# A change to a kernel

A Trainium2 kernel in raw Bass. Each change is traced through the code before it is run; then its result is given, and at the end why.

## The inputs

The reference program's inputs, by name, type and shape:

~~~text
L0_attn_hidden: float32 [16, 256, 128]
L0_attn_W_ctrl: float32 [128, 864]
L0_attn_b_ctrl: float32 [864]
L0_attn_W_block: float32 [64, 2, 2]
L0_attn_qconv_w: float32 [128, 4]
L0_attn_kconv_w: float32 [128, 4]
L0_attn_vconv_w: float32 [128, 4]
L0_attn_rms_m_w: float32 [8]
L0_attn_rms_v_w: float32 [128]
L0_attn_W_out: float32 [256, 128]
L0_attn_b_out: float32 [128]
L0_ffn_w_gate: float32 [352, 128]
L0_ffn_w_up: float32 [352, 128]
L0_ffn_w_down: float32 [128, 352]
~~~

## The kernel

This version passes the check below. Parts that the changes do not touch are left out, as marked.

~~~python
import concourse.bass as bass
from concourse import mybir
from contextlib import ExitStack
NB, NT, D = 16, 256, 128
NH, HD = 16, 8
F = 352
TAPS = 4
CT = 32
EARLY = 10
NC = NT // CT
NM = CT // 2
NTOK = NB * CT
NG = NTOK // 128
QB = 16
HH = 8
LO = D // HH
NZ = 6
# ... lines 18 to 23 stand in the diff
    ALU, ACT, AX = mybir.AluOpType, mybir.ActivationFunctionType, mybir.AxisListType
    MUL, ADD, SUB = ALU.mult, ALU.add, ALU.subtract
    with ExitStack() as ctx:
        def sb(name, shape):
            return ctx.enter_context(nc.sbuf_tensor(name, shape, fp32))
        def bank(name):
            return ctx.enter_context(nc.psum_tensor(name, [128, 512], fp32))
# ... lines 31 to 34 left out
        ident = sb("ident", [128, 128])
# ... lines 36 to 52 left out
        w_os = sb("w_os", [128, 2, 128])
        bog_row = sb("bog_row", [1, 128])
        bout_row = sb("bout_row", [1, 128])
        NWQ = 6 * 128 + F
        HID = [sb(f"HID{p}", [128, NG * F]) for p in range(2)]
        HM = sb("HM", [128, NG * F])
        wq_src = HID[1][:, 0:NWQ]
        PQ = sb("PQ", [128, 2, NM, 128])
# ... lines 61 to 66 left out
        w_dn = sb("w_dn", [128, 3, 128])
        X = sb("X", [128, NG, 128])
        XR = sb("XR", [128, NG, 128])
        XN = [sb(f"XN{p}", [128, NG, 128]) for p in range(2)]
# ... lines 71 to 73 left out
        XH, XM = sb("XH", [128, 512]), sb("XM", [128, 512])
        xq_s = sb("xq_s", [128, 4, 512 // QB])
        XQT = sb("XQT", [128, 512])
        SG = [sb(f"SG{i}", [128, F]) for i in range(2)]
        h_s = sb("h_s", [128, 4, NG * F // QB])
        HQT = [sb(f"HQT{i}", [128, 3, 128]) for i in range(2)]
        GT = [sb(f"GT{p}", [128, 512]) for p in range(2)]
        GL = sb("GL", [128, 512])
        GG = sb("GG", [128, 512])
        V2, SM = sb("V2", [128, 512]), sb("SM", [128, 512])
        v_s = sb("v_s", [128, 2, NG])
        XNT = [sb(f"XNT{p}", [128, NB, CT]) for p in range(2)]
# ... lines 86 to 89 left out
        OC = sb("OC", [128, 2, NTOK])
        VSQ = V2
        LB = [sb(f"LB{p}", [128, LO, NZ, CT]) for p in range(2)]
# ... lines 93 to 126 stand in the diff
        x_in, xr_in, z_st, ro_st, oc_in, out_st = (sem(n) for n in (
            "x_loaded", "residual_loaded", "z_stored", "reads_stored", "outs_loaded", "out_stored"))
        lb_qkv, lb_in = two("relaid_qkv_loaded"), two("relaid_rest_loaded")
# ... lines 130 to 137 stand in the diff
        def num(ch):
            return 2 * ch[0] + ch[1]
        def move(ch, d):
            return ch[0] + (ch[1] + d) // 2, (ch[1] + d) % 2
        def past(value):
            return not isinstance(value, int) or value > 0
        def counts(eng, *values):
            return [x if isinstance(x, int) else eng.snap(eng.to_reg(x)) for x in values]
# ... lines 146 to 148 left out
        def run_chunks(eng, before, body, after):
# ... lines 150 to 155 left out
            for c in (NC - 2, NC - 1):
                body((c // 2, c % 2), c)
# ... lines 158 to 163 stand in the diff
            return ap.unsqueeze(axis).broadcast_to(shape)
# ... lines 165 to 173 left out
        def even(t, n):
            return t[:, :, n, 0:CT:2]
        def odd(t, n):
# ... lines 177 to 187 stand in the diff
            if past(NM * (c - 1)):
# ... lines 189 to 207 stand in the diff
            st = s["prepb"]
            tt(GA[p][:, :, :], a0, a1, MUL).then_inc(st, 1)
# ... lines 210 to 231 stand in the diff
                steps = steps_of(sp, ch)
                (n_out_ready,) = counts(sp, num(ch) + 1)
                sp.wait_ge(s["out_ready"], n_out_ready)
# ... lines 235 to 244 left out
            def store_rest(ch):
# ... lines 246 to 258 left out
                sp.dma_start(zscr[p, 1].rearrange("b c n t -> c n b t"),
# ... lines 260 to 266 stand in the diff
                if past(n_vec):
                    sp.wait_ge(s["vec"], n_vec)
                if past(n_prepb):
# ... lines 270 to 272 left out
            def load_rest(ch):
# ... lines 274 to 279 left out
                sp.dma_start(LB[p][:, :, 3:6, :].rearrange("q l n t -> q l (n t)"),
# ... lines 281 to 289 stand in the diff
                if past(n_vsq):
                    sp.wait_ge(s["vsq"], n_vsq)
                sp.dma_start(OC[:, 1, :].rearrange("c (b t) -> c b t", t=CT),
# ... lines 293 to 355 left out
        def _(pool):
# ... lines 357 to 381 left out
            def h_round(ch):
                c = num(ch)
                quant_round(HID[ch[1]][:, :], HM[:, :], s["qhd"], 6 * c + 6, s["qhp"], 4 * c)
                g.tensor_tensor(HID[ch[1]][:, :].rearrange("q (n b) -> q n b", b=QB), HID[ch[1]][:, :].rearrange("q (n b) -> q n b", b=QB),
                                bcast(h_s[:, 1, :], 2, QB), MUL).then_inc(s["qhp"], 1)
            def state_slot(p, m):
# ... lines 388 to 401 stand in the diff
                pool.wait_ge(s["state"], NM * c + NM)
                if past(2 * c):
                    pool.wait_ge(s["rd_red"], 2 * c)
# ... lines 405 to 447 left out
                g.tensor_tensor(Z[:, 5, :], RET[:, :], CAND[:, :], MUL).then_inc(s["rc_done"], 1)
# ... lines 449 to 452 left out
                g.tensor_tensor(Z[:, 3:5, :], Z[:, 3:5, :], bcast(UPD[:, :], 1, 2), MUL).then_inc(s["rotated"], 1)
# ... lines 454 to 465 left out
                g.tensor_tensor(SM[:, :], SM[:, :], GG[:, :], MUL).then_inc(s["outsum"], 1)
# ... lines 467 to 469 left out
            def before():
                g.memset(wq_src[:, 0:768], 0.0).then_inc(cst, 1)
                g.memset(ident[:, :], 0.0).then_inc(cst, 1)
                g.memset(ones_row[:, :], 1.0).then_inc(cst, 1)
                g.memset(ones_col[:, :], 1.0).then_inc(cst, 1)
                g.memset(eps[:, 0:1], 1e-5).then_inc(cst, 1)
# ... lines 476 to 484 stand in the diff
                g.affine_select(out=ident[:, :], in_=ident[:, :], compare_op=ALU.not_equal, fill=1.0, base=0,
                                pattern=[[-1, 128]], channel_multiplier=1).then_inc(cst, 1)
# ... lines 487 to 498 left out
            def body(ch, c):
                nxt, nxt2, prv, prv2 = move(ch, 1), move(ch, 2), move(ch, -1), move(ch, -2)
# ... lines 501 to 543 left out
        def _(act):
# ... lines 545 to 605 left out
            def evac_gates(ch):
# ... lines 607 to 619 left out
                a.activation(AB[:, :], PJ[1][0:32, :], ACT.Sigmoid, bias=b_all[0:32, 6:7]).then_inc(s["pj_evac"], 1)
            def out_gate(ch):
                (k, p), c = ch, num(ch)
# ... lines 623 to 629 stand in the diff
                if past(c):
                    act.wait_ge(s["ss_ready"], c)
                if past(c - 2):
                    act.wait_ge(s["rms_sum"], c - 2)
                a.activation(SQ[:, :, :], LB[p][:, :, 0:2, :].rearrange("q l n t -> q l (n t)"), ACT.Square)\
                    .then_inc(s["sq_ready"], 1)
# ... lines 636 to 643 stand in the diff
                act.wait_ge(z_st, 16 * c)
                for f in range(2):
                    act.wait_ge(s["pj_done"], 10 * c + 9 + f)
                    a.activation(Z[:, 3 + f, :], PJ[f][:, :], ACT.Copy).then_inc(s["f_evac"], 1)
            def copy_xqt(ch):
                c = num(ch)
# ... lines 650 to 656 stand in the diff
                if past(NG * c + t - 1):
                    act.wait_ge(s["hmul"], NG * c + t - 1)
                a.activation(SG[t % 2][:, :], GATE_B[:, 0:F], ACT.Silu).then_inc(s["sg"], 1)
            def copy_ht(ch, t):
                c = num(ch)
# ... lines 662 to 675 stand in the diff
                if past(6 * c):
                    act.wait_ge(s["reads"], 6 * c)
                a.activation(R[:, 1].rearrange("q m l -> q (m l)"), banks[1], ACT.Copy).then_inc(s["r_odd"], 1)
# ... lines 679 to 700 left out
            def vec_sqrt(ch):
                c = num(ch)
                act.wait_ge(s["fin_v"], c + 1)
                a.activation(v_s[:, 0, :], VV, ACT.Sqrt, bias=eps[:, 2:3]).then_inc(s["vsd"], 1)
            def vec_scale(ch):
                c = num(ch)
# ... lines 707 to 718 stand in the diff
                copy_xnt((0, 0))
# ... lines 720 to 740 left out
                for n in range(2):
# ... lines 742 to 749 stand in the diff
                    sine(nxt)
                    evac_gates(nxt)
                    evac_rotations(nxt)
# ... lines 753 to 755 left out
                if has(c, 1):
                    squares(nxt)
                if has(c, -1):
                    reads_odd(prv)
                if has(c, 2):
                    copy_xnt(nxt2)
                if has(c, 1):
                    norms_sqrt(nxt)
# ... lines 764 to 790 left out
                if has(c, 2):
# ... lines 792 to 797 stand in the diff
                    evac_rotations(nxt2)
                if has(c, -1):
                    for t in range(1, NG):
                        copy_ht(prv, t)
# ... lines 802 to 809 stand in the diff
            def after():
                last, last2 = (NC // 2 - 1, 1), (NC // 2 - 1, 0)
# ... lines 812 to 826 left out
        def _(dve):
# ... lines 828 to 892 left out
                v.tensor_tensor(HID[ch[1]][:, t * F:(t + 1) * F], SG[t % 2][:, :], UP_B[:, 0:F], MUL).then_inc(s["hmul"], 1)
            def inv_norms(ch):
                c = num(ch)
                dve.wait_ge(s["st_ready"], c + 1)
# ... lines 897 to 907 stand in the diff
                dve.wait_ge(s["pj_evac"], 8 * c + 2)
# ... lines 909 to 921 left out
            def vec_inv(ch):
                c = num(ch)
                dve.wait_ge(s["vsd"], c + 1)
                v.reciprocal(v_s[:, 1, :], v_s[:, 0, :]).then_inc(s["vinv"], 1)
            def final_sum(ch):
                c = num(ch)
# ... lines 928 to 934 stand in the diff
                dve.wait_ge(s["gg"], c + 1)
                v.tensor_tensor(SM[:, :], SM[:, :], GG[:, :], MUL).then_inc(s["outsum"], 1)
                dve.wait_ge(xr_in, 64 * c + 64)
                dve.wait_ge(s["outsum"], c + 1)
                v.tensor_tensor(SM[:, :], SM[:, :], XR[:, :, :].rearrange("q g d -> q (g d)"), ADD)\
                    .then_inc(s["out_ready"], 1)
# ... lines 941 to 997 stand in the diff
                ln_inverse((0, 0))
                dve.wait_ge(w_in, 32)
# ... lines 1000 to 1006 stand in the diff
                for j in (2, 1, 0):
                    dve.wait_ge(cact_d, 3 - j)
                    v.tensor_tensor(tap_sum[:, :, j], tap_sum[:, :, j + 1], conv_col[:, :, j], ADD).then_inc(cact_d, 1)
# ... lines 1010 to 1018 left out
                for n in range(2):
                    ins = v.tensor_scalar(w_os[:, n, :], w_o[:, n, :], rms_cols[:, n:n + 1], None, MUL)
# ... lines 1021 to 1038 left out
            def body(ch, c):
# ... lines 1040 to 1044 left out
                def fill(m):
# ... lines 1046 to 1060 left out
                        x_magic(ch)
# ... lines 1062 to 1068 stand in the diff
                            inv_norms(nxt)
# ... lines 1070 to 1077 left out
                    if end and m == 13:
# ... lines 1079 to 1087 stand in the diff
                last, last2 = (NC // 2 - 1, 1), (NC // 2 - 1, 0)
# ... lines 1089 to 1097 left out
        def _(pe):
            mm, tr = nc.tensor.matmul, nc.tensor.transpose
# ... lines 1100 to 1114 left out
            def project(ch, u, col, first=False):
# ... lines 1116 to 1119 left out
                if col < 0:
                    o = PJ[u % 2][:, :].rearrange("q (b t) -> q b t", t=CT)
                    mm(o, w_tap[:, u - 3, TAPS - 1, :], XNT[p][:, :, :], start=True, stop=False)
                    for j in range(TAPS - 1):
# ... lines 1124 to 1126 left out
                        ins = mm(o[:, :, back:], w, XNT[p][:, :, 0:CT - back], start=False, stop=(j == TAPS - 2))
                else:
                    w = 32 if col == W_AB else 128
                    ins = mm(PJ[u % 2][0:w, :].rearrange("q (b t) -> q b t", t=CT), w_all[:, col:col + w],
                             XNT[p][:, :, :], start=True, stop=True)
                ins.then_inc(s["pj_done"], 1)
            def rotate(ch):
                c = num(ch)
                for f in range(2):
                    turn(c, 8 + f)
                    pe.wait_ge(s["sc_ready"], c + 1)
                    mm(PJ[f][:, :], w_rot[:, f].rearrange("q g e -> q (g e)"), YA[:, :], start=True, stop=True)\
                        .then_inc(s["pj_done"], 1)
# ... lines 1140 to 1154 stand in the diff
                o = R_B[x]
                for i in range(HD):
                    pq = PQ[:, x].rearrange("q m (h i j) -> q m h i j", i=HD, j=HD)[:, :, :, i, :]
                    ins = mm(o.rearrange("q (m h j) -> q m h j", h=2, j=HD), ident[:, :], pq, start=(i == 0),
                             stop=(i == HD - 1 and x == 1))
                if x == 0:
                    ins = mm(o, ident[:, :], TD[:, :, :].rearrange("q m l -> q (m l)"), start=False, stop=True)
                ins.then_inc(s["rd_red"], 1)
            def reads_sum_last(ch, x, m0, m1):
                c = num(ch)
                if m0 == 0:
                    pe.wait_ge(s["f_evac"], 2 * NC)
                    pe.wait_ge(s["reads_early"], 1 if x else 3)
                else:
                    pe.wait_ge(s["reads"], 6 * c + (1 if x else 4))
                o = R_LAST[x][:, m0 * LO:m1 * LO]
                for i in range(HD):
                    pq = PQ[:, x, m0:m1].rearrange("q m (h i j) -> q m h i j", i=HD, j=HD)[:, :, :, i, :]
                    ins = mm(o.rearrange("q (m h j) -> q m h j", h=2, j=HD), ident[:, :], pq, start=(i == 0),
                             stop=(i == HD - 1 and x == 1))
                if x == 0:
                    ins = mm(o, ident[:, :], TD[:, m0:m1, :].rearrange("q m l -> q (m l)"), start=False, stop=True)
                if m1 == NM:
                    ins.then_inc(s["rd_red"], 1)
            def sumsq(ch):
# ... lines 1180 to 1185 left out
                for i in range(HD):
                    ins = mm(SS.rearrange("q (h t) -> q h t", h=2), ident[:, :],
# ... lines 1188 to 1190 left out
            def reads_meansq(ch):
# ... lines 1192 to 1195 left out
                for j in range(HD):
                    ins = mm(RM, ident[:, :], RS[:, :].rearrange("q (n j) -> q n j", j=HD)[:, :, j],
                             start=(j == 0), stop=(j == HD - 1))
                ins.then_inc(s["rms_sum"], 1)
            def gate_up(ch, t):
# ... lines 1201 to 1209 left out
                mm(UP_B[:, 0:F], XQT[:, t * 128:(t + 1) * 128], w_gu[:, 1, :], start=True, stop=True)\
                    .then_inc(s["gu"], 1)
            def down(ch, t):
# ... lines 1213 to 1236 stand in the diff
                c, p = num(ch), ch[1]
# ... lines 1238 to 1253 stand in the diff
            def final_vec(ch):
                c = num(ch)
                pe.wait_ge(s["gl"], c + 1)
                pe.wait_ge(s["vsq"], c + 1)
# ... lines 1258 to 1269 stand in the diff
                    if u == 3:
# ... lines 1271 to 1282 left out
                for n in range(2):
                    for t in range(3):
                        w = min(128, F - 128 * t)
                        ins = tr((GATE_B, UP_B)[n][:, 128 * t:128 * t + w],
                                 wq_src[0:w, (3 * n + t) * 128:(3 * n + t + 1) * 128], ident[0:w, 0:w])
# ... lines 1288 to 1294 stand in the diff
                if c == 0:
                    project(nxt, 6, W_UG)
                    project(nxt, 7, W_AB)
                    rotate(nxt)
                    pe.wait_ge(wt_ev, 3)
                if has(c, -1):
                    reads_sum(prv, 1)
                if has(c, 2):
                    transpose_xn(nxt2)
                if has(c, 1):
                    sumsq(nxt)
                transpose_xq(ch)
                if has(c, 2):
                    project(nxt2, *TURNS[0])
# ... lines 1309 to 1320 stand in the diff
                    reads_meansq(prv)
                if has(c, 2):
                    project(nxt2, *TURNS[4])
                if has(c, 2):
                    project(nxt2, *TURNS[5])
                    project(nxt2, *TURNS[6])
                if has(c, 1):
                    out_gate(nxt)
                if c == NC - 1:
                    reads_sum_last(ch, 1, 0, EARLY)
                if has(c, -1):
                    down(prv, 0)
# ... lines 1333 to 1362 left out
    ab = np.array([(off[6] + 2 * hh + hl, off[7] + 2 * hh + hl)[n] for hh in range(HH) for n in range(2) for hl in range(2)])
# ... lines 1364 to 1390 left out
    rscr = nc.dram_tensor("reads_scratch", (2, 2, 128, LO, CT), f).ap()
# ... lines 1392 to 1394 left out
~~~

## The check

Each version is built for the chip and then run in the instruction-level simulator with its race detector on. The run must end, and the outputs must be finite and agree with the reference within bounds. A version can fail by a data race, a semaphore race, a deadlock, NaN or inf, wrong values, a read of memory that it has not written, or a refusal by the build. The simulator fills memory that was never written with NaN and refuses most reads of bytes that still belong to an earlier tile.

## Change 1, to the kernel above

~~~diff
--- before.py
+++ after.py
@@ -18,6 +18,9 @@
 TWO_PI = 6.283185307179586
 ROUND_INT = 12582912.0
 QKV = 3
+VSLOTS = 8
+KPAIRS = 8
+PREP = 15
 def build(nc, hidden, wcols, bcols, conv_rows, conv_cols, wblk, wffn_gate, wffn_up, wffn_down,
           wout, rmsm_col, rmsv_col, b_og, b_out, out, zscr, abscr, rscr):
     fp32, i32 = mybir.dt.float32, mybir.dt.int32
@@ -93,34 +96,35 @@
         ABL = [sb(f"ABL{p}", [128, 4, CT]) for p in range(2)]
         SQ = sb("SQ", [128, LO, 2 * CT])
         sr = sb("sr", [128, 2, 2 * CT])
-        QK = [sb(f"QK{p}", [128, LO, 2, CT]) for p in range(2)]
-        PR = sb("PR", [128, 2, LO, NM])
+        Q = [sb(f"Q{p}", [128, 2, NM, LO]) for p in range(2)]
+        KK = [sb(f"KK{p}", [128, NM, 4, LO]) for p in range(2)]
+        PR = sb("PR", [128, 2, NM, LO])
         CQ = sb("CQ", [128, 2, 2, NM])
         BC = [sb(f"BC{p}", [128, 2, 2, NM]) for p in range(2)]
         GA = [sb(f"GA{p}", [128, 2, NM]) for p in range(2)]
         A1B0 = sb("A1B0", [128, 2, NM])
-        T1, T2 = sb("T1", [128, LO, NM]), sb("T2", [128, LO, NM])
-        KH = [sb(f"KH{p}", [128, NM, 2, LO]) for p in range(2)]
+        T1, T2 = sb("T1", [128, NM, LO]), sb("T2", [128, LO, NM])
         S = sb("S", [128, 2 * NM + 1, 2, HD, HD])
-        MP = sb("MP", [128, 2, LO, HD])
-        PD = sb("PD", [128, 2, 2, HD])
-        DT = [sb(f"DT{p}", [128, NM, 2, LO]) for p in range(2)]
-        OP = sb("OP", [128, 2, 128])
-        OS = sb("OS", [128, 128])
+        MP = sb("MP", [128, 2, 2, HD, HD])
+        DT = [sb(f"DT{p}", [128, NM, LO, 2]) for p in range(2)]
         VP = sb("VP", [128, LO, 3])
         R = sb("R", [128, 2, NM, LO])
         TD = sb("TD", [128, NM, LO])
         RS = SQ[:, :, :].rearrange("q l t -> q (l t)")[:, 0:2 * NM * LO]
         rq = sb("rq", [128, 64])
         RO = [sb(f"RO{p}", [128, LO, CT]) for p in range(2)]
-        VH = [sb(f"VH{p}", [128, HH, 3, CT]) for p in range(2)]
+        VH = [sb(f"VH{p}", [128, HH, 2, CT]) for p in range(2)]
         PJ = [bank("PJ0"), bank("PJ1")]
-        XT_B, GATE_B, UP_B, HT_B, M_B, V_B = (bank(n) for n in ("XT_B", "GATE_B", "UP_B", "HT_B", "M_B", "V_B"))
-        R_B = [XT_B[:, 0:256], HT_B[:, 0:256]]
+        GATE_B, UP_B, T_B, O_B, K_B, D_B = (bank(n) for n in ("GATE_B", "UP_B", "T_B", "O_B", "K_B", "D_B"))
+        R_B = [T_B[:, 256:512], T_B[:, 0:256]]
         R_LAST = [PJ[0][:, 0:256], PJ[1][:, 0:256]]
-        VV = HT_B[:, 400:400 + NG]
+        VV = T_B[:, 400:400 + NG]
         SS = GATE_B[:, F:F + 4 * CT]
-        RM = XT_B[:, 256:256 + 4 * NM]
+        RM = T_B[:, 0:4 * NM]
+        KB = K_B[:, :].rearrange("q (m v l) -> q m v l", v=4, l=LO)
+        OP = D_B[:, 0:256].rearrange("q (x n) -> q x n", x=2)
+        PD = D_B[:, 256:256 + 2 * LO].rearrange("q (l x) -> q l x", x=2)
+        VR = D_B[:, 288:288 + VSLOTS * 3 * HH].rearrange("q (t g f) -> q t g f", g=HH, f=3)
         w_in, wc_in, wf_in, cst, cv, cvd, cact, cact_d, wt_tr, wt_ev = (sem(n) for n in (
             "weights_loaded", "conv_weights_loaded", "ffn_weights_loaded", "consts_set", "weights_ready", "weights_scaled", "weights_rounded", "setup_steps",
             "wt_transposed", "wt_copied"))
@@ -130,8 +134,8 @@
         ab_in, ab_st = two("alpha_beta_loaded"), sem("alpha_beta_stored")
         zq_st, vo_st, ov_in = sem("z_qkv_stored"), sem("vec_stored"), sem("vec_outs_loaded")
         names = ("ln_stats ln_aggr ln_std ln_rstd xn_ready pj_done pj_evac f_evac n_ready f_ready sc_ready "
-                 "rc_done sq_ready ss_ready st_ready ri_ready prepb cq_ready reads_early rotated prod pred delta outer osum state gs "
-                 "vprod vec reads rd_red r_odd rsq rms_sum rms_sd rms_inv vsq fin_m fin_v vsd vinv v2 sm outsum out_ready "
+                 "rc_done sq_ready ss_ready st_ready ri_ready prepb cq_ready reads_early rotated prod pred delta outer decay state gs "
+                 "vprod vec vec_out kb vr_set reads rd_red r_odd rsq rms_sum rms_sd rms_inv vsq fin_m fin_v vsd vinv v2 sm outsum out_ready "
                  "qxd qxp xq_tr xqt gu sg hmul qhd qhp ht_tr ht dn gl gg og gt").split()
         s = {n: sem(n) for n in names}
         block = ctx.enter_context(nc.Block())
@@ -158,6 +162,10 @@
             after()
         def has(c, d):
             return c is None or 0 <= c + d < NC
+        def is_chunk(c, n):
+            return isinstance(c, int) and c == n
+        def sums_bank(c):
+            return GATE_B if is_chunk(c, NC - 2) else UP_B if is_chunk(c, NC - 1) else O_B
         def bcast(ap, axis, n):
             shape = list(ap.shape)
             shape.insert(axis, n)
@@ -177,11 +185,15 @@
             return t[:, :, n, 1:CT:2]
         def heads(ap):
             return ap.rearrange("q (h i) m -> q h i m", i=HD)
+        def heads_m(ap):
+            return ap.rearrange("q m (h i) -> q m h i", i=HD)
         def coef(ap):
             return bcast(ap, 2, HD)
+        def coef_m(ap):
+            return bcast(ap.rearrange("q h m -> q m h"), 3, HD)
         def prepb_norm(eng, tt, ch):
             c, p = num(ch), ch[1]
-            base = 14 * c
+            base = PREP * c
             eng.wait_ge(s["ri_ready"], c + 1)
             if past(base):
                 eng.wait_ge(s["prepb"], base)
@@ -189,19 +201,20 @@
                 eng.wait_ge(s["state"], NM * (c - 1))
             if past(6 * (c - 2) + 4):
                 eng.wait_ge(s["reads"], 6 * (c - 2) + 4)
-            lb = LB[p][:, :, 0:2, :].rearrange("q (h i) n t -> q h i (n t)", i=HD)
-            tt(QK[p][:, :, :, :].rearrange("q (h i) n t -> q h i (n t)", i=HD), lb,
-                            bcast(sr[:, :, :], 2, HD), MUL).then_inc(s["prepb"], 1)
-            eng.wait_ge(s["prepb"], base + 1)
+            for n, out in ((0, Q[p][:, :, :, :].rearrange("q x m (h i) -> q h i m x", i=HD)),
+                           (1, KK[p][:, :, 0:2, :].rearrange("q m x (h i) -> q h i m x", i=HD))):
+                tt(out, LB[p][:, :, n, :].rearrange("q (h i) (m x) -> q h i m x", i=HD, x=2),
+                   bcast(sr[:, :, n * CT:n * CT + CT].rearrange("q h (m x) -> q h m x", x=2), 2, HD), MUL).then_inc(s["prepb"], 1)
+            eng.wait_ge(s["prepb"], base + 2)
             if past(c):
                 eng.wait_ge(s["cq_ready"], c)
-            qk = QK[p]
-            tt(PR[:, 0], odd(qk, 1), even(qk, 1), MUL).then_inc(s["prepb"], 1)
-            tt(PR[:, 1], even(qk, 0), even(qk, 1), MUL).then_inc(s["prepb"], 1)
+            k0, k1, q0 = KK[p][:, :, 0, :], KK[p][:, :, 1, :], Q[p][:, 0]
+            tt(PR[:, 0], k1, k0, MUL).then_inc(s["prepb"], 1)
+            tt(PR[:, 1], q0, k0, MUL).then_inc(s["prepb"], 1)
         def prepb_pair(eng, tt, ch):
             c, p = num(ch), ch[1]
-            base = 14 * c
-            qk, ab = QK[p], ABL[p]
+            base = PREP * c
+            ab = ABL[p]
             eng.wait_ge(ab_in[p], 16 * ch[0] + 16)
             a0, a1 = ab[:, 0:2, 0:CT:2], ab[:, 0:2, 1:CT:2]
             b0, b1 = ab[:, 2:4, 0:CT:2], ab[:, 2:4, 1:CT:2]
@@ -210,22 +223,22 @@
             tt(A1B0[:, :, :], a1, b0, MUL).then_inc(st, 1)
             eng.wait_ge(s["cq_ready"], c + 1)
             tt(BC[p][:, :, :, :], CQ[:, :, :, :], bcast(b0, 1, 2), MUL).then_inc(st, 1)
-            eng.wait_ge(st, base + 6)
-            k0, k1, q0 = even(qk, 1), odd(qk, 1), even(qk, 0)
+            eng.wait_ge(st, base + 7)
+            k0, k1, kh0, kh1 = (KK[p][:, :, n, :] for n in range(4))
+            q0 = Q[p][:, 0]
             v0, v1 = even(LB[p], 2), odd(LB[p], 2)
-            kh = KH[p][:, :, :, :].rearrange("q m x (h i) -> q x h i m", i=HD)
             bc = BC[p][:, 0]
-            tt(heads(T1[:, :, :]), heads(k0), coef(bc), MUL).then_inc(st, 1)
-            tt(kh[:, 1], heads(k1), coef(b1), MUL).then_inc(st, 1)
-            tt(kh[:, 0], heads(k0), coef(A1B0[:, :, :]), MUL).then_inc(st, 1)
-            eng.wait_ge(st, base + 8)
-            tt(heads(k1), heads(k1), coef(a0), MUL).then_inc(st, 1)
-            eng.wait_ge(st, base + 10)
+            tt(heads_m(T1[:, :, :]), heads_m(k0), coef_m(bc), MUL).then_inc(st, 1)
+            tt(heads_m(kh1), heads_m(k1), coef_m(b1), MUL).then_inc(st, 1)
+            tt(heads_m(kh0), heads_m(k0), coef_m(A1B0[:, :, :]), MUL).then_inc(st, 1)
+            eng.wait_ge(st, base + 9)
+            tt(heads_m(k1), heads_m(k1), coef_m(a0), MUL).then_inc(st, 1)
+            eng.wait_ge(st, base + 11)
             tt(k1, k1, T1[:, :, :], SUB).then_inc(st, 1)
             tt(heads(T2[:, :, :]), heads(v0), coef(bc), MUL).then_inc(st, 1)
-            eng.wait_ge(st, base + 12)
+            eng.wait_ge(st, base + 13)
             tt(v1, v1, T2[:, :, :], SUB).then_inc(st, 1)
-            tt(heads(q0), heads(q0), coef(a0), MUL).then_inc(st, 1)
+            tt(heads_m(q0), heads_m(q0), coef_m(a0), MUL).then_inc(st, 1)
         @block.sync
         def _(sp):
             def load_residual(ch):
@@ -260,7 +273,7 @@
                              Z[:, 3:, :].rearrange("c n (b t) -> c n b t", t=CT)).then_inc(z_st, 16)
             def load_qkv(ch):
                 (k, p), c = ch, num(ch)
-                n_zq_st, n_state, n_vec, n_prepb = counts(sp, 16 * c + 16, NM * (c - 1), CT * (c - 1), 14 * (c - 1))
+                n_zq_st, n_state, n_vec, n_prepb = counts(sp, 16 * c + 16, NM * (c - 1), CT * (c - 1), PREP * (c - 1))
                 sp.wait_ge(zq_st, n_zq_st)
                 if past(n_state):
                     sp.wait_ge(s["state"], n_state)
@@ -281,9 +294,9 @@
                              zscr[p, 1].rearrange("b (h l) n t -> (b h) l (n t)", l=LO)).then_inc(lb_in[p], 16)
             def relay_vec(ch):
                 (k, p), c = ch, num(ch)
-                n_vec, n_vo_st, n_fin_v, n_vsq = counts(sp, CT * c + CT, 16 * c + 16, c, c)
-                sp.wait_ge(s["vec"], n_vec)
-                sp.dma_start(rscr[p, 1].rearrange("q (g e) t -> q g e t", e=2), VH[p][:, :, 0:2, :]).then_inc(vo_st, 16)
+                n_vec, n_vo_st, n_fin_v, n_vsq = counts(sp, CT // VSLOTS * (c + 1), 16 * c + 16, c, c)
+                sp.wait_ge(s["vec_out"], n_vec)
+                sp.dma_start(rscr[p, 1].rearrange("q (g e) t -> q g e t", e=2), VH[p][:, :, :, :]).then_inc(vo_st, 16)
                 sp.wait_ge(vo_st, n_vo_st)
                 if past(n_fin_v):
                     sp.wait_ge(s["fin_v"], n_fin_v)
@@ -388,14 +401,13 @@
                 return 2 * NM if (p == 0 and m == 0) else NM * p + m
             def reads_times(ch, x, m0, m1, slot, done=s["reads"]):
                 p, n = ch[1], m1 - m0
-                q = (even if x == 0 else odd)(QK[p], 0)
-                g.tensor_tensor(PQ[:, x, m0:m1, :].rearrange("q m (l j) -> q m l j", j=HD),
-                                S[:, slot:slot + n].rearrange("q m h i j -> q m (h i) j"),
-                                bcast(q[:, :, m0:m1].rearrange("q l m -> q m l"), 3, HD), MUL).then_inc(done, 1)
+                g.tensor_tensor(PQ[:, x, m0:m1, :].rearrange("q m (h j i) -> q (m h) j i", j=HD, i=HD),
+                                S[:, slot:slot + n].rearrange("q m h j i -> q (m h) j i"),
+                                bcast(Q[p][:, x, m0:m1, :].rearrange("q m (h i) -> q (m h) i", i=HD), 2, HD), MUL).then_inc(done, 1)
             def own_delta(ch, m0, m1, done, n):
                 p = ch[1]
                 g.tensor_tensor(TD[:, m0:m1, :].rearrange("q m (h j) -> q m h j", j=HD),
-                                DT[p][:, m0:m1, 0, :].rearrange("q m (h j) -> q m h j", j=HD),
+                                DT[p][:, m0:m1, :, 0].rearrange("q m (h j) -> q m h j", j=HD),
                                 bcast(BC[p][:, 1, :, m0:m1].rearrange("q h m -> q m h"), 3, HD), MUL).then_inc(done, n)
             def reads_odd(ch):
                 c, p = num(ch), ch[1]
@@ -476,9 +488,6 @@
                 g.memset(eps[:, 1:2], 1e-12).then_inc(cst, 1)
                 g.memset(eps[:, 2:3], 1e-6).then_inc(cst, 1)
                 g.memset(S[:, 2 * NM:2 * NM + 1], 0.0).then_inc(cst, 1)
-                for p in range(2):
-                    g.memset(VH[p][:, :, 2:3, :], 1.0).then_inc(cst, 1)
-                g.memset(VH[1][:, :, 0:2, CT - 1:CT], 0.0).then_inc(cst, 1)
                 for buffer, free in ((SM, out_st), (V2, s["sm"]), (XR[:, :, :].rearrange("q g d -> q (g d)"), s["out_ready"])):
                     g.memset(buffer[:, :], 0.0).then_inc(free, 64 if free is out_st else 1)
                 pool.wait_ge(cst, 2)
@@ -623,7 +632,7 @@
                 act.wait_ge(s["og"], c + 1)
                 if past(c - 1):
                     act.wait_ge(s["gg"], c - 1)
-                a.activation(GT[p][:, :], M_B[:, :], ACT.Sigmoid).then_inc(s["gt"], 1)
+                a.activation(GT[p][:, :], O_B[:, :], ACT.Sigmoid).then_inc(s["gt"], 1)
             def squares(ch):
                 (k, p), c = ch, num(ch)
                 act.wait_ge(lb_qkv[p], 16 * k + 16)
@@ -636,8 +645,8 @@
             def norms_sqrt(ch):
                 c = num(ch)
                 act.wait_ge(s["ss_ready"], c + 1)
-                if past(14 * (c - 1) + 1):
-                    act.wait_ge(s["prepb"], 14 * (c - 1) + 1)
+                if past(PREP * (c - 1) + 2):
+                    act.wait_ge(s["prepb"], PREP * (c - 1) + 2)
                 a.activation(sr[:, :, :].rearrange("q h t -> q (h t)"), SS, ACT.Sqrt, bias=eps[:, 1:2]).then_inc(s["st_ready"], 1)
             def evac_rotations(ch):
                 c = num(ch)
@@ -650,7 +659,7 @@
                 act.wait_ge(s["xq_tr"], c + 1)
                 if past(NG * c):
                     act.wait_ge(s["gu"], NG * c)
-                a.activation(XQT[:, :], XT_B[:, :], ACT.Copy).then_inc(s["xqt"], 1)
+                a.activation(XQT[:, :], T_B[:, :], ACT.Copy).then_inc(s["xqt"], 1)
             def silu_gate(ch, t):
                 c = num(ch)
                 act.wait_ge(s["gu"], NG * c + t + 1)
@@ -662,14 +671,14 @@
                 act.wait_ge(s["ht_tr"], NG * c + t + 1)
                 if past(NG * c + t - 1):
                     act.wait_ge(s["dn"], NG * c + t - 1)
-                a.activation(HQT[t % 2][:, 0:2, :], HT_B[:, 0:256].rearrange("q (n d) -> q n d", d=128), ACT.Copy)
-                a.activation(HQT[t % 2][0:F - 256, 2, :], HT_B[0:F - 256, 256:384], ACT.Copy).then_inc(s["ht"], 1)
+                a.activation(HQT[t % 2][:, 0:2, :], T_B[:, 0:256].rearrange("q (n d) -> q n d", d=128), ACT.Copy)
+                a.activation(HQT[t % 2][0:F - 256, 2, :], T_B[0:F - 256, 256:384], ACT.Copy).then_inc(s["ht"], 1)
             def silu_down(ch):
                 c = num(ch)
                 act.wait_ge(s["dn"], NG * c + NG)
                 if past(c):
                     act.wait_ge(s["gg"], c)
-                a.activation(GL[:, :], V_B[:, :], ACT.Silu).then_inc(s["gl"], 1)
+                a.activation(GL[:, :], O_B[:, :], ACT.Silu).then_inc(s["gl"], 1)
             def reads_odd(ch, banks=R_B):
                 c = num(ch)
                 act.wait_ge(s["rd_red"], 2 * c + 1)
@@ -707,12 +716,12 @@
                 act.wait_ge(s["vinv"], c + 1)
                 act.wait_ge(s["sm"], c + 1)
                 for t in range(NG):
-                    ins = a.activation(V2[:, t * 128:(t + 1) * 128], V_B[:, t * 128:(t + 1) * 128], ACT.Copy,
+                    ins = a.activation(V2[:, t * 128:(t + 1) * 128], O_B[:, t * 128:(t + 1) * 128], ACT.Copy,
                                        scale=v_s[:, 1, t:t + 1])
                 ins.then_inc(s["v2"], 1)
             def before():
                 load_x((0, 0))
-                act.wait_ge(cst, 12)
+                act.wait_ge(cst, 9)
                 ln_sqrt((0, 0))
                 ln_normal((0, 0))
                 load_x((0, 1))
@@ -742,8 +751,8 @@
                     act.wait_ge(wt_tr, n + 1)
                     a.activation(w_gu[:, n, :], (GATE_B, UP_B)[n][:, 0:F], ACT.Copy).then_inc(wt_ev, 1)
                 act.wait_ge(wt_tr, 3)
-                a.activation(w_dn[:, 0:2, :], XT_B[:, 0:256].rearrange("q (n d) -> q n d", d=128), ACT.Copy)
-                a.activation(w_dn[0:F - 256, 2, :], XT_B[0:F - 256, 256:384], ACT.Copy).then_inc(wt_ev, 1)
+                a.activation(w_dn[:, 0:2, :], T_B[:, 0:256].rearrange("q (n d) -> q n d", d=128), ACT.Copy)
+                a.activation(w_dn[0:F - 256, 2, :], T_B[0:F - 256, 256:384], ACT.Copy).then_inc(wt_ev, 1)
             def body(ch, c):
                 nxt, nxt2, prv, prv2 = move(ch, 1), move(ch, 2), move(ch, -1), move(ch, -2)
                 if c == 0:
@@ -792,6 +801,8 @@
                     evac_qkv(nxt2, 2)
                 if has(c, 2):
                     evac_gates(nxt2)
+                if has(c, 1):
+                    out_gate(nxt)
                 if has(c, -1):
                     copy_ht(prv, 0)
                 if has(c, 2):
@@ -802,8 +813,6 @@
                     silu_down(prv)
                 if has(c, -2):
                     store_out(act, prv2, range(4))
-                if has(c, 1):
-                    out_gate(nxt)
                 if c == NC - 1:
                     vec_square(prv)
                     vec_sqrt(prv)
@@ -897,11 +906,11 @@
                 v.reciprocal(sr[:, :, :], sr[:, :, :]).then_inc(s["ri_ready"], 1)
             def pair_dots(ch):
                 c = num(ch)
-                dve.wait_ge(s["prepb"], 14 * c + 3)
-                if past(14 * (c - 1) + 6):
-                    dve.wait_ge(s["prepb"], 14 * (c - 1) + 6)
-                v.tensor_reduce(CQ[:, :, :, :].rearrange("q x h m -> q (x h) m"),
-                                PR[:, :, :, :].rearrange("q x (h i) m -> q (x h) m i", i=HD), AX.X, ADD)\
+                dve.wait_ge(s["prepb"], PREP * c + 4)
+                if past(PREP * (c - 1) + 7):
+                    dve.wait_ge(s["prepb"], PREP * (c - 1) + 7)
+                v.tensor_reduce(CQ[:, :, :, :].rearrange("q x h m -> q x m h"),
+                                PR[:, :, :, :].rearrange("q x m (h i) -> q x m h i", i=HD), AX.X, ADD)\
                     .then_inc(s["cq_ready"], 1)
             def angle_round(ch):
                 c = num(ch)
@@ -928,7 +937,7 @@
                 dve.wait_ge(s["v2"], c + 1)
                 dve.wait_ge(s["fin_m"], c + 1)
                 dve.wait_ge(out_st, 64 * c + 64)
-                v.tensor_tensor(SM[:, :], M_B[:, :], V2[:, :], ADD).then_inc(s["sm"], 1)
+                v.tensor_tensor(SM[:, :], sums_bank(c)[:, :], V2[:, :], ADD).then_inc(s["sm"], 1)
             def finish_last(ch):
                 c = num(ch)
                 dve.wait_ge(s["sm"], c + 2)
@@ -941,57 +950,78 @@
             def vec_step(ch, t, part):
                 (k, p), c = ch, num(ch)
                 n = CT * c + t
+                slot = t % VSLOTS
                 if part == 0:
                     if past(n):
                         dve.wait_ge(s["vec"], n)
-                    prev = VH[1 - p][:, :, :, CT - 1] if t == 0 else VH[p][:, :, :, t - 1]
                     v.tensor_tensor(VP[:, :, :].rearrange("q (g e) f -> q g e f", e=2),
                                     LB[p][:, :, 3:6, t].rearrange("q (g e) f -> q g e f", e=2),
-                                    bcast(prev, 2, 2), MUL).then_inc(s["vprod"], 1)
+                                    bcast(VR[:, (slot - 1) % VSLOTS], 2, 2), MUL).then_inc(s["vprod"], 1)
                 else:
                     dve.wait_ge(s["vprod"], n + 1)
-                    v.tensor_reduce(VH[p][:, :, 0:2, t], VP[:, :, :].rearrange("q (g e) f -> q g e f", e=2), AX.X, ADD)\
+                    if slot == 0 and past(n):
+                        dve.wait_ge(s["vec_out"], CT // VSLOTS * c + t // VSLOTS)
+                    v.tensor_reduce(VR[:, slot, :, 0:2], VP[:, :, :].rearrange("q (g e) f -> q g e f", e=2), AX.X, ADD)\
                         .then_inc(s["vec"], 1)
+            def vec_out(ch, t):
+                p, n = ch[1], CT * num(ch) + t
+                dve.wait_ge(s["vec"], n + 1)
+                v.tensor_copy(VH[p][:, :, :, t + 1 - VSLOTS:t + 1], VR[:, :, :, 0:2].rearrange("q t g f -> q g f t"))\
+                    .then_inc(s["vec_out"], 1)
+            def load_keys(ch, m):
+                p, n = ch[1], NM * num(ch) + m
+                if past(n):
+                    dve.wait_ge(s["outer"], n)
+                v.tensor_copy(KB, KK[p][:, m:m + KPAIRS, :, :]).then_inc(s["kb"], 1)
             def pair_step(ch, m, fill):
                 (k, p), c = ch, num(ch)
                 n = NM * c + m
-                qk, lb = QK[p], LB[p]
+                lb = LB[p]
                 slot = 2 * NM if (p == 0 and m == 0) else NM * p + m
+                new = NM * p + m + 1
                 t0 = 2 * m
+                keys = KB[:, m % KPAIRS]
                 if past(n):
                     dve.wait_ge(s["state"], n)
-                state = bcast(S[:, slot].rearrange("q h i j -> q (h i) j"), 1, 2)
-                v.tensor_tensor(MP[:, :, :, :], state, bcast(qk[:, :, 1, t0:t0 + 2].rearrange("q l t -> q t l"), 3, HD),
+                if m % KPAIRS == 0:
+                    dve.wait_ge(s["kb"], NM // KPAIRS * c + m // KPAIRS + 1)
+                v.tensor_tensor(MP[:, :, :, :, :], bcast(S[:, slot], 1, 2),
+                                bcast(keys[:, 0:2, :].rearrange("q x (h i) -> q x h i", i=HD), 3, HD),
                                 MUL).then_inc(s["prod"], 1)
                 vec_step(ch, t0, 0)
                 dve.wait_ge(s["prod"], n + 1)
-                v.tensor_reduce(PD[:, :, :, :].rearrange("q x h j -> q (x h) j"),
-                                MP[:, :, :, :].rearrange("q x (h i) j -> q (x h) j i", i=HD), AX.X, ADD)\
-                    .then_inc(s["pred"], 1)
+                v.tensor_reduce(PD.rearrange("q l x -> q x l"), MP[:, :, :, :, :].rearrange("q x h j i -> q x (h j) i"),
+                                AX.X, ADD).then_inc(s["pred"], 1)
                 vec_step(ch, t0, 1)
                 dve.wait_ge(s["pred"], n + 1)
-                v.tensor_tensor(DT[p][:, m, :, :], lb[:, :, 2, t0:t0 + 2].rearrange("q l t -> q t l"),
-                                PD[:, :, :, :].rearrange("q x h j -> q x (h j)"), SUB).then_inc(s["delta"], 1)
+                v.tensor_tensor(DT[p][:, m, :, :], lb[:, :, 2, t0:t0 + 2], PD, SUB).then_inc(s["delta"], 1)
                 fill(m)
                 dve.wait_ge(s["delta"], n + 1)
-                v.tensor_tensor(OP[:, :, :].rearrange("q x (h i j) -> q (x h) i j", i=HD, j=HD),
-                                bcast(KH[p][:, m, :, :].rearrange("q x (h i) -> q (x h) i", i=HD), 3, HD),
-                                bcast(DT[p][:, m, :, :].rearrange("q x (h j) -> q (x h) j", j=HD), 2, HD), MUL)\
+                v.tensor_tensor(OP.rearrange("q x (h j i) -> q x h j i", j=HD, i=HD),
+                                bcast(keys[:, 2:4, :].rearrange("q x (h i) -> q x h i", i=HD), 3, HD),
+                                bcast(DT[p][:, m, :, :].rearrange("q (h j) x -> q x h j", j=HD), 4, HD), MUL)\
                     .then_inc(s["outer"], 1)
                 vec_step(ch, t0 + 1, 0)
                 dve.wait_ge(s["outer"], n + 1)
-                v.tensor_tensor(OS[:, :], OP[:, 0, :], OP[:, 1, :], ADD).then_inc(s["osum"], 1)
-                vec_step(ch, t0 + 1, 1)
-                dve.wait_ge(s["osum"], n + 1)
                 if m == NM - 1:
                     if past(7 * (c - 1) + 3):
                         dve.wait_ge(s["reads"], 6 * (c - 1) + 3)
                 for hl in range(2):
-                    ins = v.scalar_tensor_tensor(S[:, NM * p + m + 1, hl].rearrange("q i j -> q (i j)"),
-                                                 S[:, slot, hl].rearrange("q i j -> q (i j)"), GA[p][:, hl, m:m + 1],
-                                                 OS[:, hl * 64:(hl + 1) * 64], MUL, ADD)
-                ins.then_inc(s["state"], 1)
+                    ins = v.scalar_tensor_tensor(S[:, new, hl].rearrange("q j i -> q (j i)"),
+                                                 S[:, slot, hl].rearrange("q j i -> q (j i)"), GA[p][:, hl, m:m + 1],
+                                                 OP[:, 0, hl * 64:(hl + 1) * 64], MUL, ADD)
+                ins.then_inc(s["decay"], 1)
+                vec_step(ch, t0 + 1, 1)
+                if m == KPAIRS - 1:
+                    load_keys(ch, KPAIRS)
+                dve.wait_ge(s["decay"], n + 1)
+                v.tensor_tensor(S[:, new].rearrange("q h j i -> q (h j i)"), S[:, new].rearrange("q h j i -> q (h j i)"),
+                                OP[:, 1], ADD).then_inc(s["state"], 1)
+                if (t0 + 2) % VSLOTS == 0:
+                    vec_out(ch, t0 + 1)
             def before():
+                v.memset(VR[:, :, :, 0:2], 0.0).then_inc(s["vr_set"], 1)
+                v.memset(VR[:, :, :, 2:3], 1.0).then_inc(s["vr_set"], 1)
                 ln_stats((0, 0))
                 dve.wait_ge(s["ln_stats"], NG)
                 ln_aggregate((0, 0))
@@ -1000,7 +1030,7 @@
                 v.tensor_scalar(ang_bias[0:64, :], b_all[0:64, 1:2], 1.0 / TWO_PI, 0.25, MUL, ADD)
                 v.tensor_scalar(ang_bias[64:128, :], b_all[64:128, 1:2], 1.0 / TWO_PI, None, MUL).then_inc(cv, 1)
                 dve.wait_ge(wc_in, 128)
-                dve.wait_ge(cst, 12)
+                dve.wait_ge(cst, 9)
                 for n in range(QKV):
                     v.tensor_tensor(w_tap[:, n], bcast(w_all[:, W_Q + 128 * n:W_Q + 128 * n + 128], 1, TAPS), conv_row[:, n], MUL)
                 v.tensor_copy(tap_sum[:, :, 3], conv_col[:, :, 3]).then_inc(cact_d, 1)
@@ -1062,7 +1092,7 @@
                     if has(c, -2):
                         if m == 6:
                             vec_inv(prv2)
-                        if m == (7 if end else 8):
+                        if m == 11:
                             final_sum(prv2)
                     if has(c, 1):
                         if m == (7 if c == 0 else 4):
@@ -1079,9 +1109,12 @@
                         reads_inv(prv)
                     if m == (14 if end else 15):
                         h_magic(ch)
-                dve.wait_ge(s["prepb"], 14 * num(ch) + 14)
+                dve.wait_ge(s["prepb"], PREP * num(ch) + PREP)
                 if past(16 * (num(ch) - 1)):
                     dve.wait_ge(vo_st, 16 * (num(ch) - 1))
+                if c == 0:
+                    dve.wait_ge(s["vr_set"], 2)
+                load_keys(ch, 0)
                 for m in range(NM):
                     pair_step(ch, m, fill)
             def after():
@@ -1140,15 +1173,17 @@
             def transpose_xq(ch):
                 c = num(ch)
                 pe.wait_ge(s["qxp"], 4 * c + 4)
-                if past(c - 1):
-                    pe.wait_ge(s["rms_sd"], c - 1)
+                if past(c):
+                    pe.wait_ge(s["r_odd"], c)
                 for t in range(NG):
-                    ins = tr(XT_B[:, t * 128:(t + 1) * 128], XH[:, t * 128:(t + 1) * 128], ident[:, :])
+                    ins = tr(T_B[:, t * 128:(t + 1) * 128], XH[:, t * 128:(t + 1) * 128], ident[:, :])
                 ins.then_inc(s["xq_tr"], 1)
             def reads_sum(ch, x):
                 c = num(ch)
                 if x == 0:
                     pe.wait_ge(s["xqt"], min(c + 2, NC) if isinstance(c, int) else c + 2)
+                    if past(c):
+                        pe.wait_ge(s["vsd"], c)
                 elif past(NG * c):
                     pe.wait_ge(s["ht"], NG * c)
                 pe.wait_ge(s["reads"], 6 * c + (1 if x else 4))
@@ -1213,24 +1248,29 @@
                 c = num(ch)
                 if t == 0:
                     pe.wait_ge(s["qhp"], 4 * c + 4)
-                    if past(c):
+                    pe.wait_ge(s["rms_sd"], c + 1)
+                    if is_chunk(c, NC - 1):
                         pe.wait_ge(s["vsd"], c)
-                    pe.wait_ge(s["r_odd"], min(c + 1, NC - 1) if isinstance(c, int) else c + 1)
-                    if past(c):
-                        pe.wait_ge(s["v2"], c)
                 if t < NG:
                     if past(NG * c + t):
                         pe.wait_ge(s["ht"], NG * c + t)
                     for n in range(3):
                         w = min(128, F - 128 * n)
-                        ins = tr(HT_B[0:w, n * 128:(n + 1) * 128], HID[ch[1]][:, t * F + 128 * n:t * F + 128 * n + w], ident[:, :])
+                        ins = tr(T_B[0:w, n * 128:(n + 1) * 128], HID[ch[1]][:, t * F + 128 * n:t * F + 128 * n + w], ident[:, :])
                     ins.then_inc(s["ht_tr"], 1)
                 if t > 0:
                     u = t - 1
+                    if t == 1:
+                        if is_chunk(c, NC - 1):
+                            pe.wait_ge(s["v2"], c)
+                        elif is_chunk(c, NC - 2):
+                            pe.wait_ge(s["sm"], c + 1)
+                        else:
+                            pe.wait_ge(s["gt"], c + 3)
                     pe.wait_ge(s["ht"], NG * c + u + 1)
                     for n in range(3):
                         w = min(128, F - 128 * n)
-                        ins = mm(V_B[:, u * 128:(u + 1) * 128], HQT[u % 2][0:w, n, :], w_dn[0:w, n, :],
+                        ins = mm(O_B[:, u * 128:(u + 1) * 128], HQT[u % 2][0:w, n, :], w_dn[0:w, n, :],
                                  start=(n == 0), stop=(n == 2))
                     ins.then_inc(s["dn"], 1)
             def out_gate(ch):
@@ -1238,16 +1278,21 @@
                 if past(c - 1):
                     pe.wait_ge(s["sm"], c - 1)
                 for t in range(NG):
-                    o = M_B[:, t * 128:(t + 1) * 128]
+                    o = O_B[:, t * 128:(t + 1) * 128]
                     mm(o, ones_row[:, :], bog_row[:, :], start=True, stop=False)
                     ins = mm(o, XNT[p][:, 4 * t:4 * t + 4, :].rearrange("q b t -> q (b t)"), w_all[:, W_OG:W_OG + 128], start=False, stop=True)
                 ins.then_inc(s["og"], 1)
             def final_reads(ch):
                 c = num(ch)
                 pe.wait_ge(oc_in, 16 * c + 16)
-                pe.wait_ge(s["gt"], min(c + 3, NC) if isinstance(c, int) else c + 3)
+                if is_chunk(c, NC - 1):
+                    pe.wait_ge(s["hmul"], NG * NC)
+                elif is_chunk(c, NC - 2):
+                    pe.wait_ge(s["sg"], NG * NC)
+                else:
+                    pe.wait_ge(s["v2"], c + 1)
                 for t in range(NG):
-                    o = M_B[:, t * 128:(t + 1) * 128]
+                    o = sums_bank(c)[:, t * 128:(t + 1) * 128]
                     mm(o, ones_row[:, :], bout_row[:, :], start=True, stop=False)
                     ins = mm(o, OC[:, 0, t * 128:(t + 1) * 128], w_os[:, 0, :], start=False, stop=True)
                 ins.then_inc(s["fin_m"], 1)
@@ -1258,12 +1303,12 @@
                 pe.wait_ge(s["r_odd"], min(c + 2, NC - 1) if isinstance(c, int) else c + 2)
                 pe.wait_ge(s["ht"], NG * (c + 1))
                 for t in range(NG):
-                    mm(V_B[:, t * 128:(t + 1) * 128], OC[:, 1, t * 128:(t + 1) * 128], w_os[:, 1, :], start=True, stop=True)
+                    mm(O_B[:, t * 128:(t + 1) * 128], OC[:, 1, t * 128:(t + 1) * 128], w_os[:, 1, :], start=True, stop=True)
                 for t in range(NG):
                     ins = mm(VV[:, t:t + 1], VSQ[:, t * 128:(t + 1) * 128], ones_col[:, :], start=True, stop=True)
                 ins.then_inc(s["fin_v"], 1)
             def before():
-                pe.wait_ge(cst, 12)
+                pe.wait_ge(cst, 9)
                 transpose_xn((0, 0))
                 pe.wait_ge(w_in, 32)
                 for u, col in TURNS:
@@ -1288,7 +1333,7 @@
                     ins.then_inc(wt_tr, 1)
                 for t in range(3):
                     w = min(128, F - 128 * t)
-                    ins = tr(XT_B[0:w, 128 * t:128 * t + 128], wq_src[:, 768 + 128 * t:768 + 128 * t + w], ident[:, :])
+                    ins = tr(T_B[0:w, 128 * t:128 * t + 128], wq_src[:, 768 + 128 * t:768 + 128 * t + w], ident[:, :])
                 ins.then_inc(wt_tr, 1)
             def body(ch, c):
                 nxt, nxt2, prv, prv2 = move(ch, 1), move(ch, 2), move(ch, -1), move(ch, -2)
@@ -1309,12 +1354,13 @@
                     project(nxt2, *TURNS[1])
                 gate_up(ch, 0)
                 if has(c, -2):
-                    final_reads(prv2)
                     final_vec(prv2)
                 for t in range(1, NG):
                     if t < 3 and has(c, 2):
                         project(nxt2, *TURNS[1 + t])
                     gate_up(ch, t)
+                    if t == 2 and has(c, -2):
+                        final_reads(prv2)
                     if t == (3 if c == NC - 1 else 2) and has(c, -1):
                         reads_sum(prv, 0)
                 if has(c, -1):
~~~

### Trace

1. The diff, in order.
- Constants `VSLOTS=8`, `KPAIRS=8`, `PREP=15`.
- Buffers: `QK`/`KH` become `Q` and `KK`. `PR`, `T1`, `MP`, `DT` are reshaped. `OP` and `PD` move to PSUM, `OS` goes, and `VH` loses its third plane.
- Banks `XT_B` and `HT_B` are merged into `T_B`, `M_B` and `V_B` into `O_B`; `K_B` and `D_B` are new. `R_B`, `VV`, `RM` now lie in `T_B`; `KB` in `K_B`; `OP`, `PD`, `VR` in `D_B`.
- Semaphores: `osum` goes; `decay`, `vec_out`, `kb`, `vr_set` come.
- `prepb_norm`/`prepb_pair` use the new layouts and 15 increments.
- `load_qkv`, `relay_vec`, `norms_sqrt`, `pair_dots` get new counts.
- `reads_times` and `own_delta` get new index orders.
- `cst` falls from 12 to 9.
- `vec_step`, `vec_out`, `load_keys`, `pair_step` are rewritten with state order `(h j i)`.
- The activations, transposes and final matmuls take `T_B`/`O_B`. `out_gate` moves earlier on ScalarE, `final_reads` moves after `gate_up` t=2, and `final_sum` moves to m=11.

2. PSUM sizes. The banks are PJ0, PJ1 and six more: eight, the number the chip has. In `D_B`, `OP` takes columns 0–255, `PD` 256–287, and `VR` 288 to 288+8·3·8=480, below 512. `KB` is 8·4·16=512. All fit.

3. PSUM operands. The Trainium skill's PSUM page states that a VectorE instruction given two PSUM tensor inputs reads the second as zeros.
- `MP` takes `S` (SBUF) and `keys` (PSUM). `DT` takes `LB` and `PD`. `OP` takes `keys` and `DT`.
- The decay takes `S` and `OP[:, 0]`. The state add takes `S` and `OP[:, 1]`. `VP` takes `LB` and `VR`.
- `final_sum` takes the sums bank and `V2`.

Each has exactly one PSUM input. Outputs are fp32. The pool instructions printed (`reads_times`, `own_delta`) touch only SBUF.

4. `prepb` counts. Norm gives Q 1, K 2, PR 3 and 4. Pair gives GA 5, A1B0 6, BC 7, T1 8, kh1 9, kh0 10, k1·a0 11, k1−T1 12, T2 13, v1 14, q0 15.
- The wait at `base + 9` covers T1 and kh1, the last earlier readers of raw `k1`. The wait at `base + 11` covers the scaled `k1`. The wait at `base + 13` covers T2.
- `pair_dots` waits for 15c+4 (PR), and for 15(c−1)+7 so that the previous `CQ` has been read by BC.
- `norms_sqrt` waits for 15(c−1)+2, the second reader of `sr`.

The numbers agree with `PREP`.

5. `cst`. Remaining increments are `wq_src`, `ident`, `ones_row`, `ones_col`, three `eps` columns, `S`, and the affine select: 9. The waits of 9 match.

6. Key bank. Chunk 0: `load_keys(ch, 0)` makes `kb` 1, and m=0 waits for 0+0+1=1. At m=7, `load_keys(ch, 8)` waits `outer` ≥ 8, which m=7's `OP` has given, so the old keys are no longer read. `kb` becomes 2, and m=8 waits for 0+1+1=2. Chunk 1 waits `outer` ≥ 16 before its first load. The rows of `KK` were finished by `PREP * num(ch) + PREP`. Does rewriting `KK[p]` two chunks later race the copy? `prepb_norm` waits `state` ≥ 16(c−1), and the pairs behind that count waited on `kb`. Closed.

7. Vector ring. t=0 reads slot 7, zeroed by `before` and awaited through `vr_set` ≥ 2 in the first chunk. The ones plane is `VR[..., 2:3]`. At t=7, `vec_out` copies slots 0–7 to `VH[..., 0:8]` after `vec` ≥ 8. At t=8, slot 0 waits `vec_out` ≥ 0+1. At t=31 the last copy makes `vec_out` 4, the value `relay_vec` awaits. Reuse of `VH` is held by the `vo_st` wait. No gap appears.

8. State update on one engine. The VectorE page warns that DRAIN does not make a read-after-write safe without a wait. `S[new]` is written by the two decays, then `dve.wait_ge(s["decay"], n + 1)` precedes the in-place add, and the next pair waits `state` ≥ n. `OP` is awaited through `outer`, `PD` through `pred`, `MP` through `prod`. Closed by those waits.

9. `O_B` sharing. Middle body c: `final_vec` (chunk c−2) writes it, and `v2` precedes `final_reads`. `sm` gets one increment from the pool's `V2` memset, so `final_sum` of c−2 brings it to c, exactly what `out_gate` of c+1 awaits. `down(prv, 1)` waits `gt` ≥ (c−1)+3=c+2, given by the gate of c+1. ScalarE now issues `out_gate(nxt)` before `copy_ht(prv, 0)`, matching TensorE's `out_gate` before `down`. No cycle shows in the printed lines; part of the fill order is left out.

10. `T_B` sharing. `transpose_xq` waits `r_odd` ≥ c, after the odd reads are copied. `reads_sum(prv, 0)` waits `xqt` ≥ c+1 and `vsd` ≥ c−1, so the `XQT` copy and the `VV` read are over. `down(prv, 0)` waits `rms_sd` ≥ c, after `RM` is read. The `reads_meansq` waits are left out. No printed conflict appears.

11. Operand ranks. `MP`, `OP` and the norm products carry four free dims. Per operand they merge: keys to (x h), j, i; `DT` to x, (h j), i; `Q` out to (h i), m, x. Each can be expressed in three. Whether the builder merges them is not shown, so nothing rests on it.

12. State layout, from writer to readers. `OP` is `"q x (h j i)"`: the key is broadcast on axis 3, so it varies with i, and `DT` on axis 4, so it varies with j. Hence S[h,j,i] accumulates delta_j·key_i. Prediction reduces `"q x h j i -> q x (h j) i"` over i: consistent.

13. Reads. `reads_times` writes `PQ[...].rearrange("q m (h j i) -> q (m h) j i")` as S[h,j,i]·q[h,i], at offset 64h+8j+i. Does the summing matmul follow? The hunk of `reads_sum` alters only waits. Its body is outside the diff: `pq = PQ[:, x].rearrange("q m (h i j) -> q m h i j", i=HD, j=HD)[:, :, :, i, :]`, accumulated over `i`, which is the stride-8 index. That index now holds j.

For h=0, output column 0, the matmuls add offsets 0, 8, 16, …, 56: S[j,0]·q[0] summed over the eight value indices j. The needed value is offsets 0–7, sum over i of S[0,i]·q[i]. So column b gets q[b]·Σ_j S[j,b] in place of Σ_i S[b,i]·q[i].

Before the change, `PQ` was laid out (h i j) and the same view was right. `reads_sum_last` keeps the old view as well.

14. Could something compensate? `TD` is added under `(h j)` with delta on j, so the output column is still meant as a value index. The state is not symmetric, since keys and deltas differ. `R` therefore gets a wrong finite vector for nonzero states, in every chunk, followed by the RMS scaling and the output projection. The numbers stay finite, because every `PQ` byte is written.

15. Weighing. The printed semaphores and bank hand-overs close. The transposed `PQ` order against the unchanged summing views is certain on every schedule and spoils the memory reads. The run is expected to end and to disagree with the reference. The residual risk is an earlier refusal over operand rank or an ordering fault in lines left out.

Verdict before the run: it gives wrong values (chance of passing: 3 in 100).

### Result

The version deadlocked.

~~~text
DeadlockException: Deadlock detected!
simulate(): machine quiescent with 16 timeline(s) still parked — deadlock:
  Core 0: ACT waits for PL, PL waits for ACT.
  The program has branches, so an instruction said to be still to come may never run.
  Core 0: ACT is stuck at I-1314 (Activation, kernel.py:635): gg (Sem187) is 0 and must be >= 1. PL I-636 (TensorTensor, kernel.py:472) would add 1, but comes 2 instructions after I-633, where PL is stuck; 5 more instructions would add to it.
  Core 0: PL is stuck at I-633 (TensorTensor, kernel.py:465): f_evac (Sem133) is 6 and 
~~~

## Trying a fix

ScalarE's `out_gate` for chunk 2, in body 1, waits `gg` ≥ 1 to reuse `GT[0]`; `gg` is 0. The pool, which would add it, is stuck with `f_evac` at 6 (threshold cut; likely 8), while `evac_rotations(nxt2)` stands behind the gate. The moved `out_gate(nxt)` set this off. Restoring its place alone leaves a cycle: `gg` of chunk 0 likely needs `gl`, hence `down(prv)`, whose write to `O_B` waits for `gt` of chunk 2. A repair must put the gate after `silu_down` on both engines; each body's start does that before `XNT` is replaced, and `O_B` needs `gl`, `gt` and `sm` waits in that order. Step 13's fault is separate: both summing views still read `PQ` as `(h i j)`.

~~~diff
--- before.py
+++ after.py
@@ -756,4 +756,6 @@
             def body(ch, c):
                 nxt, nxt2, prv, prv2 = move(ch, 1), move(ch, 2), move(ch, -1), move(ch, -2)
+                if c != 0:
+                    out_gate(ch)
                 if c == 0:
                     sine(nxt)
@@ -802,6 +804,4 @@
                 if has(c, 2):
                     evac_gates(nxt2)
-                if has(c, 1):
-                    out_gate(nxt)
                 if has(c, -1):
                     copy_ht(prv, 0)
@@ -1190,5 +1190,5 @@
                 o = R_B[x]
                 for i in range(HD):
-                    pq = PQ[:, x].rearrange("q m (h i j) -> q m h i j", i=HD, j=HD)[:, :, :, i, :]
+                    pq = PQ[:, x].rearrange("q m (h j i) -> q m h j i", i=HD, j=HD)[:, :, :, :, i]
                     ins = mm(o.rearrange("q (m h j) -> q m h j", h=2, j=HD), ident[:, :], pq, start=(i == 0),
                              stop=(i == HD - 1 and x == 1))
@@ -1205,5 +1205,5 @@
                 o = R_LAST[x][:, m0 * LO:m1 * LO]
                 for i in range(HD):
-                    pq = PQ[:, x, m0:m1].rearrange("q m (h i j) -> q m h i j", i=HD, j=HD)[:, :, :, i, :]
+                    pq = PQ[:, x, m0:m1].rearrange("q m (h j i) -> q m h j i", i=HD, j=HD)[:, :, :, :, i]
                     ins = mm(o.rearrange("q (m h j) -> q m h j", h=2, j=HD), ident[:, :], pq, start=(i == 0),
                              stop=(i == HD - 1 and x == 1))
@@ -1264,8 +1264,7 @@
                         if is_chunk(c, NC - 1):
                             pe.wait_ge(s["v2"], c)
-                        elif is_chunk(c, NC - 2):
+                        else:
                             pe.wait_ge(s["sm"], c + 1)
-                        else:
-                            pe.wait_ge(s["gt"], c + 3)
+                            pe.wait_ge(s["gt"], c + 2)
                     pe.wait_ge(s["ht"], NG * c + u + 1)
                     for n in range(3):
@@ -1276,6 +1275,8 @@
             def out_gate(ch):
                 c, p = num(ch), ch[1]
+                if past(c):
+                    pe.wait_ge(s["gt"], c)
                 if past(c - 1):
-                    pe.wait_ge(s["sm"], c - 1)
+                    pe.wait_ge(s["gl"], c - 1)
                 for t in range(NG):
                     o = O_B[:, t * 128:(t + 1) * 128]
@@ -1299,4 +1300,5 @@
             def final_vec(ch):
                 c = num(ch)
+                pe.wait_ge(s["gt"], min(c + 3, NC) if isinstance(c, int) else c + 3)
                 pe.wait_ge(s["gl"], c + 1)
                 pe.wait_ge(s["vsq"], c + 1)
@@ -1338,4 +1340,6 @@
             def body(ch, c):
                 nxt, nxt2, prv, prv2 = move(ch, 1), move(ch, 2), move(ch, -1), move(ch, -2)
+                if c != 0:
+                    out_gate(ch)
                 if c == 0:
                     project(nxt, 6, W_UG)
@@ -1371,6 +1375,4 @@
                     project(nxt2, *TURNS[5])
                     project(nxt2, *TURNS[6])
-                if has(c, 1):
-                    out_gate(nxt)
                 if c == NC - 1:
                     reads_sum_last(ch, 1, 0, EARLY)
~~~

In body c, `O_B` now passes through gate c, vector c−2, reads c−2 and down c−1, each write waiting for the last reader. Gate c needs only `gg` of chunk c−2, which body c−1 supplies. The `PQ` views now sum over keys. The new risks are that chunk 0's gate may not stand in `before`, and that `final_reads` or the tail may wait on work ordered later in left-out lines. Neither was reached before the stop, so success is somewhat more likely than not. Chance of passing: 60 in 100.

The patched version passed the check.

The run confirms the two cures together: the gate order and the `PQ` views. Neither was tested alone, and the patched version was not run on a chip. It gives up the change's early gate, and also issues the gate one body later than the kernel before the change did. "Gate c needs only `gg`" is false: ScalarE also awaits `s["og"], c + 1`. "Must" is too strong: with a third `GT` buffer, and the `gg` wait lowered by one to match, the gate of c+1 would no longer wait for `gg` of chunk c−1 (not run). Chunk 0's gate in `before` stands in left-out lines, but "Neither was reached" is false of it: ScalarE passes `s["og"], c + 1`, here 3, before the `gg` wait where it stopped, and bodies 0 and 1 issue only the gates of chunks 1 and 2, so chunk 0's gate had run.

## Why change 1 failed

ScalarE's gate of chunk 2 waits for `gg` of chunk 0. The pool issues that behind a wait on `f_evac`, whose next increments come from `evac_rotations(nxt2)`, which stands after the gate on ScalarE. An engine cannot pass its own unmet wait, so neither engine moves. Before the change the gate stood after `silu_down(prv)`, and `M_B` and `V_B` were separate banks. A chip should hang likewise (not run), since the PSUM page calls ScalarE's queue strict FIFO. For the second fault: the sum must run over the index that the state shares with the query, here the key index.

The trace in hindsight. Step 9 went wrong. It wrote that `down(prv, 1)` waits for `gt` ≥ c+2, "given by the gate of c+1", and "No cycle shows in the printed lines". It checked only the `sm` wait of TensorE's `out_gate` and never asked what ScalarE's gate waits for. The printed `act.wait_ge(s["gg"], c - 1)`, taken for chunk c+1, demands `gg` ≥ c, which includes chunk c−1, the very chunk whose `down` is waiting. The message reports another cycle through the same gate, by way of `f_evac` and `evac_rotations(nxt2)`, and the step did not look at that one either. Step 9 saw the call move ahead of `copy_ht(prv, 0)` and only compared it with TensorE's order.

Step 15's claim that the semaphores close, and its expectation that the run ends, fall with step 9. Step 4 has a harmless slip: T1 reads `k0`, not raw `k1`, which `kh1` reads; its counts stand. Steps 12 to 14 found, by the code, a second fault that the deadlock hid; the patched version changes both `PQ` views to `(h j i)`, though no run tested that part alone.

To carry over. When a call is moved earlier on an in-order engine, or two uses are merged into one PSUM bank, substitute one middle chunk into every wait inside the call. Check that no increment which those waits need lies behind the call on its engine, or behind another engine's wait on the call's result or on anything issued after it.
